# A change to a kernel

A Trainium2 kernel in raw Bass. Each change is traced through the code before it is run; then its result is given, and at the end why.

## The inputs

From the reference program:

~~~python
kernel_name = 'mk_recurrent_d1_jaxref_r4_a17ca3'
~~~

The reference program's inputs, by name, type and shape:

~~~text
L0_attn_x: float32 [4, 1024, 256]
L0_attn_Wq: float32 [256, 256]
L0_attn_Wk: float32 [256, 128]
L0_attn_Wv: float32 [256, 128]
L0_attn_Wo: float32 [256, 256]
L0_attn_lambda_q1: float32 [8]
L0_attn_lambda_k1: float32 [8]
L0_attn_lambda_q2: float32 [8]
L0_attn_lambda_k2: float32 [8]
L0_attn_rms_w: float32 [16]
L0_ffn_router_W: float32 [2, 256, 6]
L0_ffn_router_b: float32 [2, 6]
L0_ffn_gate_bias: float32 [2, 6]
L0_ffn_exp_Wup: float32 [6, 256, 256]
L0_ffn_exp_bup: float32 [6, 256]
L0_ffn_exp_Wg: float32 [6, 256, 256]
L0_ffn_exp_bg: float32 [6, 256]
L0_ffn_exp_Wdown: float32 [6, 256, 256]
L0_ffn_exp_bdown: float32 [6, 256]
L0_ffn_share_Wup: float32 [256, 512]
L0_ffn_share_bup: float32 [512]
L0_ffn_share_Wg: float32 [256, 256]
L0_ffn_share_bg: float32 [256]
L0_ffn_share_Wdown: float32 [256, 256]
L0_ffn_share_bdown: float32 [256]
L0_ffn_norm_w: float32 [2, 256]
~~~

## The kernel

This version passes the check below. Parts that the changes do not touch are left out, as marked.

~~~python
from contextlib import ExitStack
import math
import numpy as np
import concourse.bass as bass
from concourse import mybir
F32 = mybir.dt.float32
F32R = mybir.dt.float32r
BF16 = mybir.dt.bfloat16
ALU = mybir.AluOpType
ACT = mybir.ActivationFunctionType
AX = mybir.AxisListType.X
P = 128
B, T, E = 4, 1024, 256
N = B * T
KT = E // P
C = 512
TB = C // P
NCH = N // C
NQ, NK, KVH, HD = 32, 16, 8, 8
VD = 2 * HD
MAPS = NQ // KVH
UNITS = B * KVH
NEXP, NSH, LAYERS = 6, 2, 2
NE = NEXP + NSH
A_STEPS, B_STEPS, C_STEPS, D_STEPS = 38, 10, 66, 6
LAMBDA_INIT = 0.8 - 0.6 * math.exp(-0.3 * 12)
SCALE = HD ** -0.5
NEG = -1e30
SQ_MAX = 2.0 ** 64
ZROWS = 96
SROWS = ZROWS + 2
GROUPS = [(h, j) for h in range(2) for j in range(4 * (h + 1))]
JOBS = MAPS * len(GROUPS)
MAXP = [(i, 0, mp) for i in range(4) for mp in range(2)] + \
       [(i, p, mp) for i in range(4, 8) for p in range(2) for mp in range(2)]
MAXA = 8
LEAD = 42
PRING = 8
SHIFT_B_AT, OT_B_AT, OT_A_AT, SHIFT_A_AT = 9, 12, 24, 27
OT_EVAC_B_AT, OT_EVAC_A_AT = 2, 18
VALUES_AT = 1
W_UP, W_GATE, W_DOWN, NW = 0, NE, NE + NEXP + 1, NE + 2 * (NEXP + 1)
class Steps:
    def __init__(self, eng, sem):
        self.eng, self.sem, self.base, self.n = eng, sem, 0, 0
    def done(self, ins):
        self.n += 1
        ins.then_inc(self.sem, 1)
    def wait(self):
        self.eng.wait_ge(self.sem, self.base + self.n)
# ... lines 51 to 53 left out
    def leave(self, turns):
        assert self.n == self.per, (self.n, self.per)
        self.base, self.n = self.start + turns * self.per, 0
def build(nc, t, out):
    with ExitStack() as ctx:
        def sb(name, shape, dt=F32):
            return ctx.enter_context(nc.sbuf_tensor(name, shape, dt))
        def sem(name):
            return ctx.enter_context(nc.semaphore(name))
        def dram(name, shape, dt=F32):
            return nc.dram_tensor(name, shape, dt).ap()
# ... lines 65 to 67 left out
        x_scr = dram("x_scr", (NCH, P, KT, C))
        a_scr = dram("a_scr", (UNITS, 2 * TB, P, 2 * VD))
        WH = sb("WH", [P, NW, 512], F32R)
        WL = sb("WL", [P, NW, 512], F32R)
# ... lines 72 to 84 left out
        wT = sb("wT", [32, 2, C], F32R)
        whl = sb("whl", [32, 16, 32], F32R)
        selw = sb("selw", [32, NEXP, P], F32R)
        bdr = sb("bdr", [32, 2, E], F32R)
# ... lines 89 to 101 left out
        (lamv, lamp, lams, lame, lamneg, sgn, bup, bg, bds, nw, rmsw, mv, bst, rst, epsn) = carve(small, [
            (4, HD), (2, HD), (2,), (2,), (1,), (1,), (NE, KT), (NEXP + 1, KT), (KT,), (LAYERS, KT), (1,),
            (TB, 2), (TB, 6), (TB,), (1,)])
        qhl, khl = carve(rbuf, [(2, 2, 2, C), (2, 2, C)])
        xin, xst, cosT, sinT, ropeA, ropeB, roped, vst = carve(fbuf, [
            (2, TB, E), (KT, C), (T,), (T,), (C,), (C,), (C,), (TB, P)])
# ... lines 108 to 114 left out
        xh, xl, hh, hl, uh, ul = carve(rbuf, [(2, KT, C), (2, KT, C), (KT, C), (KT, C), (2, KT, C), (2, KT, C)])
        h32, su, ysb, sq, rs, xc = carve(fbuf, [(2, KT, C), (2, KT, C), (KT, C), (KT, C), (C,), (2, KT, C)])
# ... lines 117 to 133 left out
        (rb, gb, upper, thr, lgt, gg, biased, cmp, r1, r2, sel, wgt, rsum, bdst) = carve32([
            (LAYERS, NEXP), (LAYERS, NEXP), (NEXP, NEXP), (NEXP,), (16, 32), (16, NEXP), (16, NEXP),
            (16, NEXP, NEXP), (16, NEXP), (16, NEXP), (16, NEXP), (16, NEXP), (16,), (E,)])
        lgT = cmp.rearrange("p a b c -> p (a b c)")[:, 0:C]
        ps = ctx.enter_context(nc.psum_tensor("ps", [P, 8, 512], F32))
# ... lines 139 to 163 left out
        b_ot_out, b_ot_turned, b_ot_read, b_attn = (
            sem("b_ot_out"), sem("b_ot_turned"), sem("b_ot_read"), sem("b_attn"))
        b_attn_out = [sem(f"b_attn_out{h}") for h in range(2)]
        a_x_out = sem("a_x_out")
        c_xin = [sem(f"c_xin{h}") for h in range(2)]
        c_xout = sem("c_xout")
        c_xh, c_xl, c_up, c_h, c_hl = sem("c_xh"), sem("c_xl"), sem("c_up"), sem("c_h"), sem("c_hl")
        c_gate, c_silu, c_wb, c_u = sem("c_gate"), sem("c_silu"), sem("c_wb"), sem("c_u")
        c_uh, c_ul, c_down, c_y, c_sq = sem("c_uh"), sem("c_ul"), sem("c_down"), sem("c_y"), sem("c_sq")
        c_ms, c_ln, c_rs, c_xnew = sem("c_ms"), sem("c_ln"), sem("c_rs"), sem("c_xnew")
        c_logits, c_logits_read, c_lg, c_re, c_wT = (
            sem("c_logits"), sem("c_logits_read"), sem("c_lg"), sem("c_re"), sem("c_wT"))
        d_gin = sem("d_gin")
# ... lines 177 to 181 left out
        N_CONSTS = 23
        FFN_W_STEPS = 2 * NW + 2
        @block.sync
        def _(sp):
# ... lines 186 to 219 left out
            def stores(b, h):
                c1 = 2 * b + h + 1
                sp.wait_ge(a_xt, KT * c1)
                sp.dma_start(x_scr[c1 - 1], xst).then_inc(a_x_out, 16)
                sp.wait_ge(a_split, 3 * c1)
                t0 = C * h
                for a in range(2):
                    for part in range(2):
                        d = q_scr[part].rearrange("(d a) (b g) m t -> a d b (g m) t", a=2, b=B)
                        sp.dma_start(d[a, :, b, :, t0:t0 + C].bitcast(F32),
                                     qhl[:, h, a, part].bitcast(F32)).then_inc(a_qk_out[h], 16)
                for part in range(2):
                    d = k_scr[:, part].rearrange("d (b g) s t -> d b (g s) t", b=B)
                    sp.dma_start(d[:, b, :, t0:t0 + C].bitcast(F32),
                                 khl[:, h, part].bitcast(F32)).then_inc(a_qk_out[h], 16)
                sp.wait_ge(a_vst, c1)
                for k in range(TB):
                    d = v_scr[b, :, t0 + k * P:t0 + (k + 1) * P, :].rearrange("g p d -> p g d")
                    sp.dma_start(d, vst[:, k].rearrange("p (g d) -> p g d", g=KVH)).then_inc(a_v_out, 16)
# ... lines 239 to 267 left out
            def store_attn(u, h):
                sp.wait_ge(b_attn, 2 * u + h + 1)
                sp.dma_start(a_scr[u, TB * h:TB * (h + 1)].rearrange("k p d -> p k d"),
                             attn_st[:, h]).then_inc(b_attn_out[h], 16)
# ... lines 272 to 292 left out
            unit(UNITS - 1, 1, False, True)
            store_attn(UNITS - 1, 1)
            total = LAYERS * NCH
            sp.wait_ge(a_x_out, 16 * NCH)
            sp.wait_ge(b_exp, JOBS * UNITS)
            sp.wait_ge(b_pv, JOBS * UNITS)
            sp.wait_ge(b_ot_turned, 2 * UNITS)
            for h in range(2):
                sp.wait_ge(b_attn_out[h], 16 * UNITS)
            def load_state(c, x, par):
                sp.dma_start(xc[:, par], x_scr[x]).then_inc(c_xin[par], 16)
            def c_turn(cc, par):
                sp.wait_ge(c_xout, 16 * cc)
                sp.wait_ge(c_y, 2 * cc + 2)
                load_state(cc + 2, (cc + 2) % NCH, par)
                sp.wait_ge(c_xnew, 2 * cc + 2)
                sp.dma_start(x_scr[cc % NCH], ysb).then_inc(c_xout, 16)
            load_state(0, 0, 0)
            load_state(1, 1, 1)
            with sp.Fori(0, total // 2 - 1) as i:
                c_turn(2 * i, 0)
                c_turn(2 * i + 1, 1)
            for cc in range(total - 2, total):
                sp.wait_ge(c_xnew, 2 * cc + 2)
                sp.dma_start(x_scr[cc % NCH], ysb).then_inc(c_xout, 16)
            sp.wait_ge(c_xout, 16 * total)
            xr = t["L0_attn_x"].rearrange("b (h k p) e -> (b h) p k e", h=2, p=P)
            ov = out.rearrange("b (h k p) e -> (b h) p k e", h=2, p=P)
            av = a_scr.rearrange("(b g) (h k) p d -> b h g p k d", b=B, h=2)
# ... lines 322 to 324 left out
            def d_chunk(b, h, first):
                c = 2 * b + h
                if not first:
                    sp.wait_ge(d_turned, c)
                d_load(b, h)
                if not first:
                    sp.wait_ge(d_silu, KT * c)
                sp.dma_start(gT, x_scr[c]).then_inc(d_gin, 16)
                if not first:
                    sp.wait_ge(d_out, 16 * c)
                sp.dma_start(xres, xr[c]).then_inc(d_in, 16)
                sp.wait_ge(d_fin, 2 * c + 2)
                sp.dma_start(ov[c], xres).then_inc(d_out, 16)
# ... lines 338 to 416 left out
        def _(pe):
# ... lines 418 to 456 left out
            ST, MX, OT, TR = 0, 2, 6, 7
# ... lines 458 to 551 left out
            HB, ZB, YB, WB, LB = 0, 2, 4, 6, 7
# ... lines 553 to 556 left out
            def product(o, w, m, hi, lo, start, stop):
                n = 0
                for k in range(KT):
                    cols = slice(E * k + P * m, E * k + P * (m + 1))
                    for ww, xx in ((WH, hi), (WL, hi), (WH, lo)):
                        ins = pe.matmul(o, ww[:, w, cols], xx[:, k], start=(start and n == 0),
                                        stop=(stop and n == 3 * KT - 1))
                        n += 1
                return ins
            def up(cc, e, par, first=False):
                G = NE * cc + e
                if e == 0:
                    pe.wait_ge(c_xl, KT * (cc + 1))
                for m in range(KT):
                    if not first:
                        pe.wait_ge(c_h, 4 * G - 4 + 2 * m + 2)
                    product(ps[:, HB + m], W_UP + e, m, xh[:, par], xl[:, par], True, True).then_inc(c_up, 1)
            def gate(cc, e, first=False):
                G = NE * cc + e
                pe.wait_ge(c_hl, 2 * G + 2)
                for m in range(KT):
                    if not first:
                        pe.wait_ge(c_silu, 2 * G - 2 + m + 1)
                    product(ps[:, ZB + m], W_GATE + min(e, NEXP), m, hh, hl, True, True).then_inc(c_gate, 1)
            def down(cc, d, par, first_chunk=False):
                D = (NEXP + 1) * cc + d
                dp = (par + d) % 2
                if d == 0:
                    if not first_chunk:
                        pe.wait_ge(c_y, 2 * cc)
                    for m in range(KT):
                        for part in range(2):
                            pe.matmul(ps[:, YB + m], bdr[:, part, P * m:P * (m + 1)], wT[:, par],
                                      start=(part == 0), stop=False)
                pe.wait_ge(c_ul, 2 * D + 2)
                for m in range(KT):
                    ins = product(ps[:, YB + m], W_DOWN + d, m, uh[:, dp], ul[:, dp], False, d == NEXP)
                ins.then_inc(c_down, 1)
            def expert_weight(cc, e, par, first=False):
                if e == 0:
                    pe.wait_ge(c_wT, cc + 1)
                if not first:
                    pe.wait_ge(c_u, 2 * (NE * cc + (e if e else -1)))
                pe.matmul(ps[:, WB], selw[:, e], wT[:, par], start=True, stop=True).then_inc(c_wb, 1)
            def route(cc, par):
                pe.wait_ge(c_xin[par], 16 * (cc // 2 + 1))
                for k in range(KT):
                    ins = pe.matmul(ps[0:32, LB, :], rw[:, k, :], xc[:, par, k], start=(k == 0), stop=(k == KT - 1))
                ins.then_inc(c_logits, 1)
            def mean_square(cc):
                pe.wait_ge(c_sq, 2 * cc + 2)
                for m in range(KT):
                    ins = pe.matmul(ps[:, LB], meanw[:, :], sq[:, m], start=(m == 0), stop=(m == KT - 1))
                ins.then_inc(c_ms, 1)
            def chunk(cc, par, first, last):
                for e in range(NE):
                    if e == 4 and not last:
                        if not first:
                            pe.wait_ge(c_ln, cc)
                        route(cc + 1, 1 - par)
                    if e < NE - 1:
                        up(cc, e + 1, par)
                    elif not last:
                        up(cc + 1, 0, 1 - par)
                    if e == 0:
                        if not first:
                            down(cc - 1, NEXP, 1 - par)
                    elif e != NE - 1:
                        down(cc, e - 1, par, first)
                    if e < NE - 1:
                        gate(cc, e + 1)
                    elif not last:
                        gate(cc + 1, 0)
                    if e + 1 < NEXP:
                        expert_weight(cc, e + 1, par)
                    elif e == NE - 1 and not last:
                        expert_weight(cc + 1, 0, 1 - par)
                    if e == 2 and not first:
                        pe.wait_ge(c_logits_read, cc + 1)
                        mean_square(cc - 1)
            route(0, 0)
            up(0, 0, 0, True)
            gate(0, 0, True)
# ... lines 640 to 644 left out
                chunk(2 * i + 2, 0, False, False)
            chunk(total - 1, 1, False, True)
            down(total - 1, NEXP, 1)
            pe.wait_ge(c_ln, total - 1)
            mean_square(total - 1)
            pe.wait_ge(c_ln, total)
            pe.wait_ge(c_y, 2 * total)
            def d_chunk(c, first):
                pe.wait_ge(d_an, c + 1)
                if not first:
                    pe.wait_ge(d_aT, 2 * c)
                for m in range(KT):
                    for k in range(TB):
                        last = pe.transpose(ps[:, m, k * P:(k + 1) * P], ain[:, k, m * P:(m + 1) * P], ident[:, :])
                last.then_inc(d_turned, 1)
                pe.wait_ge(d_aT, 2 * c + 2)
                if not first:
                    pe.wait_ge(d_s, 2 * c)
                for m in range(KT):
                    for k in range(KT):
                        last = pe.matmul(ps[:, 2 + m], wo[:, k, m * P:(m + 1) * P], aT[:, k],
                                         start=(k == 0), stop=(k == KT - 1))
                last.then_inc(d_proj, 1)
                pe.wait_ge(d_s, 2 * c + 2)
                if not first:
                    pe.wait_ge(d_fin, 2 * c)
                for k in range(TB):
                    for m in range(KT):
                        last = pe.transpose(ps[:, 4 + k // 2, (k % 2) * E + m * P:(k % 2) * E + (m + 1) * P],
                                            sT[:, m, k * P:(k + 1) * P], ident[:, :])
                last.then_inc(d_back, 1)
# ... lines 676 to 680 left out
        def _(act):
# ... lines 682 to 684 left out
            def proj_chunk(b, h, first):
# ... lines 686 to 688 left out
                act.wait_ge(a_transposed, c + 1)
                if not first:
                    act.wait_ge(a_proj_v, c)
                    act.wait_ge(a_x_out, 16 * c)
                for m in range(KT):
                    act.copy(xst[:, m], ps[:, m]).then_inc(a_xt, 1)
                act.wait_ge(a_proj_v, c + 1)
                if not first:
                    act.wait_ge(a_v_out, 16 * TB * c)
                act.copy(vst.rearrange("p k n -> p (k n)"), ps[:, 6]).then_inc(a_vst, 1)
            proj_chunk(0, 0, True)
            proj_chunk(0, 1, False)
            with act.Fori(1, B) as b:
                proj_chunk(b, 0, False)
                proj_chunk(b, 1, False)
            act.wait_ge(a_split, 3 * NCH)
            act.wait_ge(a_v_out, 16 * TB * NCH)
            act.wait_ge(a_transposed, NCH)
            def ot_evacuate(u, h):
                act.wait_ge(b_pv, JOBS * u + (16 if h == 0 else JOBS))
                if not (isinstance(u, int) and u == 0 and h == 0):
                    act.wait_ge(b_ot_turned, 2 * u + h)
                act.copy(otsb, ps[:, 6]).then_inc(b_ot_out, 1)
            def unit(u, par, first):
                for s in range(JOBS):
                    (h, j), m = GROUPS[s // MAPS], s % MAPS
                    act.wait_ge(b_scores, JOBS * u + s + 1)
                    if m == 0 and not (first and s < PRING):
                        act.wait_ge(b_pv, JOBS * u + s - MAPS)
                    t0 = max(0, P * j - C * h)
                    act.activation(probs[:, s % PRING, t0:C], ps[:, s % 2, t0:C], ACT.Exp, scale=SCALE
                                   ).then_inc(b_exp, 1)
                    if s == OT_EVAC_B_AT and not first:
                        ot_evacuate(u - 1, 1)
                    if s == OT_EVAC_A_AT:
                        ot_evacuate(u, 0)
# ... lines 725 to 732 left out
            act.wait_ge(ffn_w_ready, FFN_W_STEPS)
            def split_x(cc, par, first):
                act.wait_ge(c_xin[par], 16 * (cc // 2 + 1))
                if not first:
                    act.wait_ge(c_up, 2 * NE * (cc - 1))
                for k in range(KT):
                    act.copy(xh[:, par, k], xc[:, par, k]).then_inc(c_xh, 1)
            def hidden(cc, e, m, gp, first=0):
                G = NE * cc + e
                act.wait_ge(c_up, 2 * G + m + 1)
                if first < 1 and m == 0:
                    act.wait_ge(c_gate, 2 * G)
                act.activation(hh[:, m], ps[:, m], ACT.Identity, bias=bup[:, e, m:m + 1]).then_inc(c_h, 1)
                if first < 1:
                    act.wait_ge(c_u, 2 * (G - 2) + m + 1)
                act.activation(h32[:, gp, m], ps[:, m], ACT.Identity, bias=bup[:, e, m:m + 1]).then_inc(c_h, 1)
            def chunk(cc, par, first, last):
                for e in range(NE):
                    G = NE * cc + e
                    for m in range(KT):
                        act.wait_ge(c_gate, 2 * G + m + 1)
                        if e == 0:
                            if not first:
                                act.wait_ge(c_u, 2 * G - 1 + m)
                        elif not (first and e == 1):
                            act.wait_ge(c_ul, 2 * ((NEXP + 1) * cc + e - 1) - 1 + m)
                        act.activation(su[:, e % 2, m], ps[:, 2 + m], ACT.Silu,
                                       bias=bg[:, min(e, NEXP), m:m + 1]).then_inc(c_silu, 1)
                    for m in range(KT):
                        if e < NE - 1:
                            hidden(cc, e + 1, m, (e + 1) % 2, first=1 if (first and e == 0) else 0)
                        elif not last:
                            hidden(cc + 1, 0, m, 0)
                        if e != NEXP:
                            d = min(e, NEXP)
                            D = (NEXP + 1) * cc + d
                            act.wait_ge(c_u, 2 * G + m + 1)
                            if m == 0 and not (first and d < 2):
                                act.wait_ge(c_down, D - 1)
                            act.copy(uh[:, (par + d) % 2, m], su[:, e % 2, m]).then_inc(c_uh, 1)
                    if e == 1 and not first:
                        square(cc - 1, False)
                    if e == 3:
                        if not first:
                            inv_rms(cc - 1)
                        if not last:
                            split_x(cc + 1, 1 - par, first)
                    if e == 5 and not last:
                        route_exp(cc + 1)
            def square(cc, first):
                for m in range(KT):
                    act.wait_ge(c_y, 2 * cc + m + 1)
                    act.activation(sq[:, m], ysb[:, m], ACT.Square).then_inc(c_sq, 1)
            def inv_rms(cc):
                act.wait_ge(c_ms, cc + 1)
                act.activation(rs, ps[:, 7], ACT.Ln, bias=epsn).then_inc(c_ln, 1)
                act.wait_ge(c_ln, cc + 1)
                act.activation(rs, rs, ACT.Exp, scale=-0.5).then_inc(c_rs, 1)
            def route_exp(cc):
                act.wait_ge(c_lg, cc + 1)
                act.activation(wgt, gg, ACT.Exp).then_inc(c_re, 1)
            split_x(0, 0, True)
            route_exp(0)
            for m in range(KT):
                hidden(0, 0, m, 0, first=1)
            chunk(0, 0, True, False)
            total = LAYERS * NCH
            with act.Fori(0, total // 2 - 1) as i:
# ... lines 801 to 805 left out
            def d_chunk(c, first):
                act.wait_ge(d_ss, c + 1)
                act.activation(dsd, dss, ACT.Sqrt).then_inc(d_sd, 1)
                act.wait_ge(d_turned, c + 1)
                if not first:
                    act.wait_ge(d_proj, c)
                for m in range(KT):
                    act.copy(aT[:, m], ps[:, m]).then_inc(d_aT, 1)
                if not first:
                    act.wait_ge(d_s, 2 * c)
                act.wait_ge(d_gin, 16 * (c + 1))
                for m in range(KT):
                    act.activation(sgT[:, m], gT[:, m], ACT.Silu).then_inc(d_silu, 1)
            act.wait_ge(c_xnew, 2 * total)
            d_chunk(0, True)
            with act.Fori(1, NCH) as c:
                d_chunk(c, False)
        @block.vector
        def _(dve):
            st = Steps(dve, dve_step)
            def go(ins):
                st.done(ins)
                st.wait()
# ... lines 829 to 898 left out
            TR = 7
# ... lines 900 to 975 left out
            dve.wait_ge(b_ot_turned, 2 * UNITS)
            def split_x(cc, par):
                for k in range(KT):
                    dve.wait_ge(c_xh, KT * cc + k + 1)
                    dve.tensor_tensor(xl[:, par, k], xc[:, par, k], xh[:, par, k].bitcast(F32), ALU.subtract
                                      ).then_inc(c_xl, 1)
            def hidden_low(cc, e, m, gp):
                G = NE * cc + e
                dve.wait_ge(c_h, 4 * G + 2 * m + 2)
                dve.tensor_tensor(hl[:, m], h32[:, gp, m], hh[:, m].bitcast(F32), ALU.subtract).then_inc(c_hl, 1)
            def gated(cc, e, m):
                G = NE * cc + e
                dve.wait_ge(c_silu, 2 * G + m + 1)
                s = su[:, e % 2, m]
                if e < NEXP:
                    go(dve.tensor_tensor(s, s, h32[:, e % 2, m], ALU.mult))
                    dve.wait_ge(c_wb, NEXP * cc + e + 1)
                    dve.tensor_tensor(s, s, ps[:, 6], ALU.mult).then_inc(c_u, 1)
                elif e == NEXP:
                    dve.tensor_tensor(s, s, h32[:, e % 2, m], ALU.mult).then_inc(c_u, 1)
                else:
                    go(dve.tensor_tensor(s, s, h32[:, e % 2, m], ALU.mult))
                    dve.tensor_tensor(s, s, su[:, 0, m], ALU.add).then_inc(c_u, 1)
            def u_low(cc, e, m, par):
                d = min(e, NEXP)
                D = (NEXP + 1) * cc + d
                dve.wait_ge(c_uh, 2 * D + m + 1)
                dve.tensor_tensor(ul[:, (par + d) % 2, m], su[:, e % 2, m], uh[:, (par + d) % 2, m].bitcast(F32),
                                  ALU.subtract).then_inc(c_ul, 1)
            def residual(cc, par, first):
                if not first:
                    dve.wait_ge(c_xout, 16 * cc)
                dve.wait_ge(c_down, (NEXP + 1) * (cc + 1))
                for m in range(KT):
                    dve.scalar_tensor_tensor(ysb[:, m], ps[:, 4 + m], bds[:, m:m + 1], xc[:, par, m], ALU.add, ALU.add
                                             ).then_inc(c_y, 1)
            def new_x(cc, layer):
                dve.wait_ge(c_rs, cc + 1)
                for m in range(KT):
                    w = nw[:, layer, m:m + 1] if isinstance(layer, int) else \
                        nw.rearrange("p j k -> p (j k)")[:, bass.ds(layer * KT + m, 1)]
                    dve.scalar_tensor_tensor(ysb[:, m], ysb[:, m], w, rs, ALU.mult, ALU.mult).then_inc(c_xnew, 1)
            def lay(v, layer):
                return v[:, layer] if isinstance(layer, int) else \
                    v.rearrange("p j k -> p (j k)")[:, bass.ds(layer * NEXP, NEXP)]
            def route_a(cc):
                dve.wait_ge(c_logits, cc + 1)
                dve.tensor_copy(lgT, ps[0:32, 7]).then_inc(c_logits_read, 1)
            def route_b(cc, layer):
                dve.wait_ge(c_logits_read, cc + 1)
                go(dve.transpose(lgt.rearrange("p a b -> p (a b)"), lgT))
                lg = lgt[:, :, 0:NEXP] if isinstance(layer, int) and layer == 0 else \
                    (lgt[:, :, NEXP:2 * NEXP] if isinstance(layer, int) else lgt[:, :, bass.ds(layer * NEXP, NEXP)])
                go(dve.tensor_tensor(gg, lg, lay(rb, layer).unsqueeze(1).broadcast_to((32, 16, NEXP)), ALU.add))
                go(dve.tensor_tensor(biased, gg, lay(gb, layer).unsqueeze(1).broadcast_to((32, 16, NEXP)), ALU.add))
                go(dve.tensor_tensor(cmp, biased.unsqueeze(2).broadcast_to((32, 16, NEXP, NEXP)),
                                     biased.unsqueeze(3).broadcast_to((32, 16, NEXP, NEXP)), ALU.is_gt))
                go(dve.tensor_tensor(cmp, cmp, upper.unsqueeze(1).broadcast_to((32, 16, NEXP, NEXP)), ALU.mult))
                st.done(dve.tensor_reduce(r1, cmp, AX, ALU.add))
                go(dve.tensor_reduce(r2, cmp.rearrange("p n e j -> p n j e"), AX, ALU.add))
                go(dve.tensor_tensor(r1, r1, r2, ALU.subtract))
                go(dve.tensor_tensor(sel, r1, thr.unsqueeze(1).broadcast_to((32, 16, NEXP)), ALU.is_lt))
                st.done(dve.tensor_tensor(gg, gg, sel, ALU.mult))
                go(dve.tensor_scalar(r1, sel, -NEG, NEG, ALU.mult, ALU.add))
                go(dve.tensor_tensor(gg, gg, r1, ALU.add))
                go(dve.tensor_reduce(rsum, gg, AX, ALU.max))
                dve.tensor_tensor(gg, gg, rsum.unsqueeze(2).broadcast_to((32, 16, NEXP)), ALU.subtract
                                  ).then_inc(c_lg, 1)
            def route_c(cc, par):
                dve.wait_ge(c_re, cc + 1)
                go(dve.tensor_reduce(rsum, wgt, AX, ALU.add))
                go(dve.reciprocal(rsum, rsum))
                go(dve.tensor_tensor(wgt, wgt, rsum.unsqueeze(2).broadcast_to((32, 16, NEXP)), ALU.mult))
                go(dve.tensor_copy(whl[:, :, 0:NEXP], wgt))
                go(dve.tensor_tensor(whl[:, :, NEXP:2 * NEXP], wgt, whl[:, :, 0:NEXP].bitcast(F32), ALU.subtract))
                go(dve.transpose(lgT, whl[:, :, :].rearrange("p a b -> p (a b)").bitcast(F32)))
                dve.tensor_copy(wT[:, par], lgT).then_inc(c_wT, 1)
            def chunk(cc, par, first, last, layer_now, layer_next):
                for e in range(NE):
                    gated(cc, e, 0)
                    for m in range(KT):
                        if e < NE - 1:
                            hidden_low(cc, e + 1, m, (e + 1) % 2)
                        elif not last:
                            hidden_low(cc + 1, 0, m, 0)
                    gated(cc, e, 1)
                    if e != NEXP:
                        for m in range(KT):
                            u_low(cc, e, m, par)
                    if e == 0 and not first:
                        residual(cc - 1, 1 - par, False)
                    if e == 4:
                        if not first:
                            new_x(cc - 1, layer_now)
                        if not last:
                            route_a(cc + 1)
                    if e == 5 and not last:
                        route_b(cc + 1, layer_next)
                        split_x(cc + 1, 1 - par)
                    if e == 6 and not last:
                        route_c(cc + 1, 1 - par)
            split_x(0, 0)
            dve.wait_ge(ffn_w_ready, FFN_W_STEPS)
            route_a(0)
            route_b(0, 0)
            route_c(0, 0)
            for m in range(KT):
                hidden_low(0, 0, m, 0)
            total = LAYERS * NCH
            chunk(0, 0, True, False, 0, 0)
            with dve.Fori(0, total // 2 - 1) as i:
# ... lines 1087 to 1089 left out
                st.leave(total // 2 - 1)
            chunk(total - 1, 1, False, True, LAYERS - 1, None)
            residual(total - 1, 1, False)
            new_x(total - 1, LAYERS - 1)
            def d_chunk(c, first):
                dve.wait_ge(d_in, 16 * (KVH + 1) * (c + 1))
                af = ain.rearrange("p k n -> p (k n)")
                a16 = ain.rearrange("p k (h d) -> p (k h) d", d=VD)
                go(dve.tensor_scalar(dsq, af, SQ_MAX, -SQ_MAX, ALU.min, ALU.max))
                go(dve.scalar_tensor_tensor(dsq, dsq, 2.0 ** -8, dsq, ALU.mult, ALU.mult))
                go(dve.tensor_reduce(dss, dsq.rearrange("p (n d) -> p n d", d=VD), AX, ALU.add))
                st.done(dve.tensor_scalar(dfin, dss, SQ_MAX * SQ_MAX * 2.0 ** -8, None, ALU.is_lt))
                dve.tensor_scalar(dss, dss, 2.0 ** -8 / VD, 1e-6 * 2.0 ** -16, ALU.mult, ALU.add
                                  ).then_inc(d_ss, 1)
                dve.wait_ge(d_sd, c + 1)
                go(dve.reciprocal(dsd, dsd))
                go(dve.scalar_tensor_tensor(dsd, dsd, 2.0 ** -8, dfin, ALU.mult, ALU.mult))
                dve.tensor_tensor(a16, a16, dsd.unsqueeze(2).broadcast_to((P, TB * 16, VD)), ALU.mult
                                  ).then_inc(d_an, 1)
                dve.wait_ge(d_proj, c + 1)
                if not first:
                    dve.wait_ge(d_back, c)
                for m in range(KT):
                    dve.wait_ge(d_silu, 2 * c + m + 1)
                    dve.tensor_tensor(sT[:, m], ps[:, 2 + m], sgT[:, m], ALU.mult).then_inc(d_s, 1)
                dve.wait_ge(d_back, c + 1)
                xf = xres.rearrange("p k n -> p (k n)")
                dve.tensor_tensor(xf[:, 0:C], xf[:, 0:C], ps[:, 4], ALU.add).then_inc(d_fin, 1)
                dve.tensor_tensor(xf[:, C:2 * C], xf[:, C:2 * C], ps[:, 5], ALU.add).then_inc(d_fin, 1)
            d_chunk(0, True)
# ... lines 1120 to 1123 left out
_INS = ["L0_attn_x", "L0_attn_Wq", "L0_attn_Wk", "L0_attn_Wv", "L0_attn_Wo",
# ... lines 1125 to 1141 left out
def kernel(**inputs):
# ... lines 1143 to 1146 left out
    for name, a in [(n, inputs[n]) for n in _INS] + list(shape_constants().items()):
        a = np.ascontiguousarray(a)
        arrays["in_" + name] = a
        aps[name] = nc.dram_tensor("in_" + name, a.shape, mybir.dt.from_np(a.dtype), kind="ExternalInput").ap()
    out = nc.dram_tensor("out_x", (B, T, E), F32, kind="ExternalOutput").ap()
# ... lines 1152 to 1155 left out
~~~

## The check

Each version is built for the chip and then run in the instruction-level simulator with its race detector on. The run must end, and the outputs must be finite and agree with the reference within bounds. A version can fail by a data race, a semaphore race, a deadlock, NaN or inf, wrong values, a read of memory that it has not written, or a refusal by the build. The simulator fills memory that was never written with NaN and refuses most reads of bytes that still belong to an earlier tile.

## Change 1, to the kernel above

~~~diff
--- before.py
+++ after.py
@@ -164,13 +164,13 @@
         b_ot_out, b_ot_turned, b_ot_read, b_attn = (
             sem("b_ot_out"), sem("b_ot_turned"), sem("b_ot_read"), sem("b_attn"))
         b_attn_out = [sem(f"b_attn_out{h}") for h in range(2)]
-        a_x_out = sem("a_x_out")
+        x_stored = sem("x_stored")
         c_xin = [sem(f"c_xin{h}") for h in range(2)]
-        c_xout = sem("c_xout")
-        c_xh, c_xl, c_up, c_h, c_hl = sem("c_xh"), sem("c_xl"), sem("c_up"), sem("c_h"), sem("c_hl")
+        c_xh, c_xl, c_up, c_h32, c_hl = (
+            sem("c_xh"), sem("c_xl"), sem("c_up"), sem("c_h32"), sem("c_hl"))
         c_gate, c_silu, c_wb, c_u = sem("c_gate"), sem("c_silu"), sem("c_wb"), sem("c_u")
         c_uh, c_ul, c_down, c_y, c_sq = sem("c_uh"), sem("c_ul"), sem("c_down"), sem("c_y"), sem("c_sq")
-        c_ms, c_ln, c_rs, c_xnew = sem("c_ms"), sem("c_ln"), sem("c_rs"), sem("c_xnew")
+        c_ms, c_msread, c_ln, c_rs, c_xnew = sem("c_ms"), sem("c_msread"), sem("c_ln"), sem("c_rs"), sem("c_xnew")
         c_logits, c_logits_read, c_lg, c_re, c_wT = (
             sem("c_logits"), sem("c_logits_read"), sem("c_lg"), sem("c_re"), sem("c_wT"))
         d_gin = sem("d_gin")
@@ -220,7 +220,7 @@
             def stores(b, h):
                 c1 = 2 * b + h + 1
                 sp.wait_ge(a_xt, KT * c1)
-                sp.dma_start(x_scr[c1 - 1], xst).then_inc(a_x_out, 16)
+                sp.dma_start(x_scr[c1 - 1], xst).then_inc(x_stored, 16)
                 sp.wait_ge(a_split, 3 * c1)
                 t0 = C * h
                 for a in range(2):
@@ -293,7 +293,7 @@
             unit(UNITS - 1, 1, False, True)
             store_attn(UNITS - 1, 1)
             total = LAYERS * NCH
-            sp.wait_ge(a_x_out, 16 * NCH)
+            sp.wait_ge(x_stored, 16 * NCH)
             sp.wait_ge(b_exp, JOBS * UNITS)
             sp.wait_ge(b_pv, JOBS * UNITS)
             sp.wait_ge(b_ot_turned, 2 * UNITS)
@@ -302,11 +302,11 @@
             def load_state(c, x, par):
                 sp.dma_start(xc[:, par], x_scr[x]).then_inc(c_xin[par], 16)
             def c_turn(cc, par):
-                sp.wait_ge(c_xout, 16 * cc)
+                sp.wait_ge(x_stored, 16 * (NCH + cc))
                 sp.wait_ge(c_y, 2 * cc + 2)
                 load_state(cc + 2, (cc + 2) % NCH, par)
                 sp.wait_ge(c_xnew, 2 * cc + 2)
-                sp.dma_start(x_scr[cc % NCH], ysb).then_inc(c_xout, 16)
+                sp.dma_start(x_scr[cc % NCH], ysb).then_inc(x_stored, 16)
             load_state(0, 0, 0)
             load_state(1, 1, 1)
             with sp.Fori(0, total // 2 - 1) as i:
@@ -314,8 +314,8 @@
                 c_turn(2 * i + 1, 1)
             for cc in range(total - 2, total):
                 sp.wait_ge(c_xnew, 2 * cc + 2)
-                sp.dma_start(x_scr[cc % NCH], ysb).then_inc(c_xout, 16)
-            sp.wait_ge(c_xout, 16 * total)
+                sp.dma_start(x_scr[cc % NCH], ysb).then_inc(x_stored, 16)
+            sp.wait_ge(x_stored, 16 * (NCH + total))
             xr = t["L0_attn_x"].rearrange("b (h k p) e -> (b h) p k e", h=2, p=P)
             ov = out.rearrange("b (h k p) e -> (b h) p k e", h=2, p=P)
             av = a_scr.rearrange("(b g) (h k) p d -> b h g p k d", b=B, h=2)
@@ -569,7 +569,7 @@
                     pe.wait_ge(c_xl, KT * (cc + 1))
                 for m in range(KT):
                     if not first:
-                        pe.wait_ge(c_h, 4 * G - 4 + 2 * m + 2)
+                        pe.wait_ge(c_h32, 2 * G - 1 + m)
                     product(ps[:, HB + m], W_UP + e, m, xh[:, par], xl[:, par], True, True).then_inc(c_up, 1)
             def gate(cc, e, first=False):
                 G = NE * cc + e
@@ -578,16 +578,16 @@
                     if not first:
                         pe.wait_ge(c_silu, 2 * G - 2 + m + 1)
                     product(ps[:, ZB + m], W_GATE + min(e, NEXP), m, hh, hl, True, True).then_inc(c_gate, 1)
-            def down(cc, d, par, first_chunk=False):
+            def down_bias(cc, par, first=False):
+                if not first:
+                    pe.wait_ge(c_y, 2 * cc)
+                for m in range(KT):
+                    for part in range(2):
+                        pe.matmul(ps[:, YB + m], bdr[:, part, P * m:P * (m + 1)], wT[:, par],
+                                  start=(part == 0), stop=False)
+            def down(cc, d, par):
                 D = (NEXP + 1) * cc + d
                 dp = (par + d) % 2
-                if d == 0:
-                    if not first_chunk:
-                        pe.wait_ge(c_y, 2 * cc)
-                    for m in range(KT):
-                        for part in range(2):
-                            pe.matmul(ps[:, YB + m], bdr[:, part, P * m:P * (m + 1)], wT[:, par],
-                                      start=(part == 0), stop=False)
                 pe.wait_ge(c_ul, 2 * D + 2)
                 for m in range(KT):
                     ins = product(ps[:, YB + m], W_DOWN + d, m, uh[:, dp], ul[:, dp], False, d == NEXP)
@@ -610,19 +610,19 @@
                 ins.then_inc(c_ms, 1)
             def chunk(cc, par, first, last):
                 for e in range(NE):
-                    if e == 4 and not last:
-                        if not first:
-                            pe.wait_ge(c_ln, cc)
-                        route(cc + 1, 1 - par)
                     if e < NE - 1:
                         up(cc, e + 1, par)
                     elif not last:
                         up(cc + 1, 0, 1 - par)
-                    if e == 0:
+                    if e == 0 and not first:
+                        down(cc - 1, NEXP, 1 - par)
+                    if e == 1:
+                        down_bias(cc, par, first)
                         if not first:
-                            down(cc - 1, NEXP, 1 - par)
-                    elif e != NE - 1:
-                        down(cc, e - 1, par, first)
+                            pe.wait_ge(c_logits_read, cc + 1)
+                            mean_square(cc - 1)
+                    if e > 1:
+                        down(cc, e - 2, par)
                     if e < NE - 1:
                         gate(cc, e + 1)
                     elif not last:
@@ -631,9 +631,10 @@
                         expert_weight(cc, e + 1, par)
                     elif e == NE - 1 and not last:
                         expert_weight(cc + 1, 0, 1 - par)
-                    if e == 2 and not first:
-                        pe.wait_ge(c_logits_read, cc + 1)
-                        mean_square(cc - 1)
+                    if e == 2 and not last:
+                        if not first:
+                            pe.wait_ge(c_msread, cc)
+                        route(cc + 1, 1 - par)
             route(0, 0)
             up(0, 0, 0, True)
             gate(0, 0, True)
@@ -645,9 +646,7 @@
                 chunk(2 * i + 2, 0, False, False)
             chunk(total - 1, 1, False, True)
             down(total - 1, NEXP, 1)
-            pe.wait_ge(c_ln, total - 1)
             mean_square(total - 1)
-            pe.wait_ge(c_ln, total)
             pe.wait_ge(c_y, 2 * total)
             def d_chunk(c, first):
                 pe.wait_ge(d_an, c + 1)
@@ -689,7 +688,7 @@
                 act.wait_ge(a_transposed, c + 1)
                 if not first:
                     act.wait_ge(a_proj_v, c)
-                    act.wait_ge(a_x_out, 16 * c)
+                    act.wait_ge(x_stored, 16 * c)
                 for m in range(KT):
                     act.copy(xst[:, m], ps[:, m]).then_inc(a_xt, 1)
                 act.wait_ge(a_proj_v, c + 1)
@@ -737,15 +736,25 @@
                     act.wait_ge(c_up, 2 * NE * (cc - 1))
                 for k in range(KT):
                     act.copy(xh[:, par, k], xc[:, par, k]).then_inc(c_xh, 1)
-            def hidden(cc, e, m, gp, first=0):
+            def hidden(cc, e, gp, first=False):
                 G = NE * cc + e
-                act.wait_ge(c_up, 2 * G + m + 1)
-                if first < 1 and m == 0:
-                    act.wait_ge(c_gate, 2 * G)
-                act.activation(hh[:, m], ps[:, m], ACT.Identity, bias=bup[:, e, m:m + 1]).then_inc(c_h, 1)
-                if first < 1:
-                    act.wait_ge(c_u, 2 * (G - 2) + m + 1)
-                act.activation(h32[:, gp, m], ps[:, m], ACT.Identity, bias=bup[:, e, m:m + 1]).then_inc(c_h, 1)
+                for m in range(KT):
+                    act.wait_ge(c_up, 2 * G + m + 1)
+                    if not first and m == 0:
+                        act.wait_ge(c_gate, 2 * G)
+                    act.activation(hh[:, m], ps[:, m], ACT.Identity, bias=bup[:, e, m:m + 1])
+                    if not first:
+                        act.wait_ge(c_u, 2 * (G - 2) + m + 1)
+                    act.activation(h32[:, gp, m], ps[:, m], ACT.Identity, bias=bup[:, e, m:m + 1]
+                                   ).then_inc(c_h32, 1)
+            def split_u(cc, d, par, first):
+                e = d if d < NEXP else NE - 1
+                D = (NEXP + 1) * cc + d
+                for m in range(KT):
+                    act.wait_ge(c_u, 2 * (NE * cc + e) + m + 1)
+                    if m == 0 and not (first and d < 2):
+                        act.wait_ge(c_down, D - 1)
+                    act.copy(uh[:, (par + d) % 2, m], su[:, e % 2, m]).then_inc(c_uh, 1)
             def chunk(cc, par, first, last):
                 for e in range(NE):
                     G = NE * cc + e
@@ -758,34 +767,30 @@
                             act.wait_ge(c_ul, 2 * ((NEXP + 1) * cc + e - 1) - 1 + m)
                         act.activation(su[:, e % 2, m], ps[:, 2 + m], ACT.Silu,
                                        bias=bg[:, min(e, NEXP), m:m + 1]).then_inc(c_silu, 1)
-                    for m in range(KT):
-                        if e < NE - 1:
-                            hidden(cc, e + 1, m, (e + 1) % 2, first=1 if (first and e == 0) else 0)
-                        elif not last:
-                            hidden(cc + 1, 0, m, 0)
-                        if e != NEXP:
-                            d = min(e, NEXP)
-                            D = (NEXP + 1) * cc + d
-                            act.wait_ge(c_u, 2 * G + m + 1)
-                            if m == 0 and not (first and d < 2):
-                                act.wait_ge(c_down, D - 1)
-                            act.copy(uh[:, (par + d) % 2, m], su[:, e % 2, m]).then_inc(c_uh, 1)
                     if e == 1 and not first:
                         square(cc - 1, False)
-                    if e == 3:
+                    if e < NE - 1:
+                        hidden(cc, e + 1, (e + 1) % 2, first=first and e == 0)
+                    elif not last:
+                        hidden(cc + 1, 0, 0)
+                    if e == 5:
                         if not first:
                             inv_rms(cc - 1)
                         if not last:
-                            split_x(cc + 1, 1 - par, first)
-                    if e == 5 and not last:
-                        route_exp(cc + 1)
+                            route_exp(cc + 1)
+                    elif e == 6:
+                        split_u(cc, 5, par, first)
+                    else:
+                        split_u(cc, min(e, NEXP), par, first)
+                    if e == 3 and not last:
+                        split_x(cc + 1, 1 - par, first)
             def square(cc, first):
                 for m in range(KT):
                     act.wait_ge(c_y, 2 * cc + m + 1)
                     act.activation(sq[:, m], ysb[:, m], ACT.Square).then_inc(c_sq, 1)
             def inv_rms(cc):
-                act.wait_ge(c_ms, cc + 1)
-                act.activation(rs, ps[:, 7], ACT.Ln, bias=epsn).then_inc(c_ln, 1)
+                act.wait_ge(c_msread, cc + 1)
+                act.activation(rs, rs, ACT.Ln, bias=epsn).then_inc(c_ln, 1)
                 act.wait_ge(c_ln, cc + 1)
                 act.activation(rs, rs, ACT.Exp, scale=-0.5).then_inc(c_rs, 1)
             def route_exp(cc):
@@ -793,8 +798,7 @@
                 act.activation(wgt, gg, ACT.Exp).then_inc(c_re, 1)
             split_x(0, 0, True)
             route_exp(0)
-            for m in range(KT):
-                hidden(0, 0, m, 0, first=1)
+            hidden(0, 0, 0, first=True)
             chunk(0, 0, True, False)
             total = LAYERS * NCH
             with act.Fori(0, total // 2 - 1) as i:
@@ -979,10 +983,12 @@
                     dve.wait_ge(c_xh, KT * cc + k + 1)
                     dve.tensor_tensor(xl[:, par, k], xc[:, par, k], xh[:, par, k].bitcast(F32), ALU.subtract
                                       ).then_inc(c_xl, 1)
-            def hidden_low(cc, e, m, gp):
+            def hidden_low(cc, e):
                 G = NE * cc + e
-                dve.wait_ge(c_h, 4 * G + 2 * m + 2)
-                dve.tensor_tensor(hl[:, m], h32[:, gp, m], hh[:, m].bitcast(F32), ALU.subtract).then_inc(c_hl, 1)
+                for m in range(KT):
+                    dve.wait_ge(c_h32, 2 * G + m + 1)
+                    dve.tensor_tensor(hl[:, m], h32[:, e % 2, m], hh[:, m].bitcast(F32), ALU.subtract
+                                      ).then_inc(c_hl, 1)
             def gated(cc, e, m):
                 G = NE * cc + e
                 dve.wait_ge(c_silu, 2 * G + m + 1)
@@ -996,19 +1002,23 @@
                 else:
                     go(dve.tensor_tensor(s, s, h32[:, e % 2, m], ALU.mult))
                     dve.tensor_tensor(s, s, su[:, 0, m], ALU.add).then_inc(c_u, 1)
-            def u_low(cc, e, m, par):
-                d = min(e, NEXP)
+            def u_low(cc, d, par):
+                e = d if d < NEXP else NE - 1
                 D = (NEXP + 1) * cc + d
-                dve.wait_ge(c_uh, 2 * D + m + 1)
-                dve.tensor_tensor(ul[:, (par + d) % 2, m], su[:, e % 2, m], uh[:, (par + d) % 2, m].bitcast(F32),
-                                  ALU.subtract).then_inc(c_ul, 1)
+                for m in range(KT):
+                    dve.wait_ge(c_uh, 2 * D + m + 1)
+                    dve.tensor_tensor(ul[:, (par + d) % 2, m], su[:, e % 2, m], uh[:, (par + d) % 2, m].bitcast(F32),
+                                      ALU.subtract).then_inc(c_ul, 1)
             def residual(cc, par, first):
                 if not first:
-                    dve.wait_ge(c_xout, 16 * cc)
+                    dve.wait_ge(x_stored, 16 * (NCH + cc))
                 dve.wait_ge(c_down, (NEXP + 1) * (cc + 1))
                 for m in range(KT):
                     dve.scalar_tensor_tensor(ysb[:, m], ps[:, 4 + m], bds[:, m:m + 1], xc[:, par, m], ALU.add, ALU.add
                                              ).then_inc(c_y, 1)
+            def keep_mean_square(cc):
+                dve.wait_ge(c_ms, cc + 1)
+                dve.tensor_copy(rs, ps[:, 7]).then_inc(c_msread, 1)
             def new_x(cc, layer):
                 dve.wait_ge(c_rs, cc + 1)
                 for m in range(KT):
@@ -1021,26 +1031,31 @@
             def route_a(cc):
                 dve.wait_ge(c_logits, cc + 1)
                 dve.tensor_copy(lgT, ps[0:32, 7]).then_inc(c_logits_read, 1)
-            def route_b(cc, layer):
-                dve.wait_ge(c_logits_read, cc + 1)
-                go(dve.transpose(lgt.rearrange("p a b -> p (a b)"), lgT))
-                lg = lgt[:, :, 0:NEXP] if isinstance(layer, int) and layer == 0 else \
-                    (lgt[:, :, NEXP:2 * NEXP] if isinstance(layer, int) else lgt[:, :, bass.ds(layer * NEXP, NEXP)])
-                go(dve.tensor_tensor(gg, lg, lay(rb, layer).unsqueeze(1).broadcast_to((32, 16, NEXP)), ALU.add))
-                go(dve.tensor_tensor(biased, gg, lay(gb, layer).unsqueeze(1).broadcast_to((32, 16, NEXP)), ALU.add))
-                go(dve.tensor_tensor(cmp, biased.unsqueeze(2).broadcast_to((32, 16, NEXP, NEXP)),
-                                     biased.unsqueeze(3).broadcast_to((32, 16, NEXP, NEXP)), ALU.is_gt))
-                go(dve.tensor_tensor(cmp, cmp, upper.unsqueeze(1).broadcast_to((32, 16, NEXP, NEXP)), ALU.mult))
-                st.done(dve.tensor_reduce(r1, cmp, AX, ALU.add))
-                go(dve.tensor_reduce(r2, cmp.rearrange("p n e j -> p n j e"), AX, ALU.add))
-                go(dve.tensor_tensor(r1, r1, r2, ALU.subtract))
-                go(dve.tensor_tensor(sel, r1, thr.unsqueeze(1).broadcast_to((32, 16, NEXP)), ALU.is_lt))
-                st.done(dve.tensor_tensor(gg, gg, sel, ALU.mult))
-                go(dve.tensor_scalar(r1, sel, -NEG, NEG, ALU.mult, ALU.add))
-                go(dve.tensor_tensor(gg, gg, r1, ALU.add))
-                go(dve.tensor_reduce(rsum, gg, AX, ALU.max))
-                dve.tensor_tensor(gg, gg, rsum.unsqueeze(2).broadcast_to((32, 16, NEXP)), ALU.subtract
-                                  ).then_inc(c_lg, 1)
+            def route_b(cc, layer, part):
+                if part == 0:
+                    dve.wait_ge(c_logits_read, cc + 1)
+                    go(dve.transpose(lgt.rearrange("p a b -> p (a b)"), lgT))
+                    lg = lgt[:, :, 0:NEXP] if isinstance(layer, int) and layer == 0 else \
+                        (lgt[:, :, NEXP:2 * NEXP] if isinstance(layer, int)
+                         else lgt[:, :, bass.ds(layer * NEXP, NEXP)])
+                    go(dve.tensor_tensor(gg, lg, lay(rb, layer).unsqueeze(1).broadcast_to((32, 16, NEXP)), ALU.add))
+                    go(dve.tensor_tensor(biased, gg, lay(gb, layer).unsqueeze(1).broadcast_to((32, 16, NEXP)),
+                                         ALU.add))
+                elif part == 1:
+                    go(dve.tensor_tensor(cmp, biased.unsqueeze(2).broadcast_to((32, 16, NEXP, NEXP)),
+                                         biased.unsqueeze(3).broadcast_to((32, 16, NEXP, NEXP)), ALU.is_gt))
+                    go(dve.tensor_tensor(cmp, cmp, upper.unsqueeze(1).broadcast_to((32, 16, NEXP, NEXP)), ALU.mult))
+                    st.done(dve.tensor_reduce(r1, cmp, AX, ALU.add))
+                    go(dve.tensor_reduce(r2, cmp.rearrange("p n e j -> p n j e"), AX, ALU.add))
+                else:
+                    go(dve.tensor_tensor(r1, r1, r2, ALU.subtract))
+                    go(dve.tensor_tensor(sel, r1, thr.unsqueeze(1).broadcast_to((32, 16, NEXP)), ALU.is_lt))
+                    st.done(dve.tensor_tensor(gg, gg, sel, ALU.mult))
+                    go(dve.tensor_scalar(r1, sel, -NEG, NEG, ALU.mult, ALU.add))
+                    go(dve.tensor_tensor(gg, gg, r1, ALU.add))
+                    go(dve.tensor_reduce(rsum, gg, AX, ALU.max))
+                    dve.tensor_tensor(gg, gg, rsum.unsqueeze(2).broadcast_to((32, 16, NEXP)), ALU.subtract
+                                      ).then_inc(c_lg, 1)
             def route_c(cc, par):
                 dve.wait_ge(c_re, cc + 1)
                 go(dve.tensor_reduce(rsum, wgt, AX, ALU.add))
@@ -1053,34 +1068,38 @@
             def chunk(cc, par, first, last, layer_now, layer_next):
                 for e in range(NE):
                     gated(cc, e, 0)
-                    for m in range(KT):
-                        if e < NE - 1:
-                            hidden_low(cc, e + 1, m, (e + 1) % 2)
-                        elif not last:
-                            hidden_low(cc + 1, 0, m, 0)
+                    if e < NE - 1:
+                        hidden_low(cc, e + 1)
+                    elif not last:
+                        hidden_low(cc + 1, 0)
                     gated(cc, e, 1)
-                    if e != NEXP:
-                        for m in range(KT):
-                            u_low(cc, e, m, par)
-                    if e == 0 and not first:
-                        residual(cc - 1, 1 - par, False)
-                    if e == 4:
-                        if not first:
+                    if e == 6:
+                        u_low(cc, 5, par)
+                    elif e != 5:
+                        u_low(cc, min(e, NEXP), par)
+                    if not first:
+                        if e == 0:
+                            residual(cc - 1, 1 - par, False)
+                        if e == 1:
+                            keep_mean_square(cc - 1)
+                        if e == 6:
                             new_x(cc - 1, layer_now)
-                        if not last:
+                    if not last:
+                        if e == 2:
                             route_a(cc + 1)
-                    if e == 5 and not last:
-                        route_b(cc + 1, layer_next)
-                        split_x(cc + 1, 1 - par)
-                    if e == 6 and not last:
-                        route_c(cc + 1, 1 - par)
+                        if e in (2, 3, 4):
+                            route_b(cc + 1, layer_next, e - 2)
+                        if e == 5:
+                            split_x(cc + 1, 1 - par)
+                        if e == 6:
+                            route_c(cc + 1, 1 - par)
             split_x(0, 0)
             dve.wait_ge(ffn_w_ready, FFN_W_STEPS)
             route_a(0)
-            route_b(0, 0)
+            for part in range(3):
+                route_b(0, 0, part)
             route_c(0, 0)
-            for m in range(KT):
-                hidden_low(0, 0, m, 0)
+            hidden_low(0, 0)
             total = LAYERS * NCH
             chunk(0, 0, True, False, 0, 0)
             with dve.Fori(0, total // 2 - 1) as i:
@@ -1090,6 +1109,7 @@
                 st.leave(total // 2 - 1)
             chunk(total - 1, 1, False, True, LAYERS - 1, None)
             residual(total - 1, 1, False)
+            keep_mean_square(total - 1)
             new_x(total - 1, LAYERS - 1)
             def d_chunk(c, first):
                 dve.wait_ge(d_in, 16 * (KVH + 1) * (c + 1))
~~~

### Trace

1. Hunks in order.
- Semaphores: `a_x_out` and `c_xout` become `x_stored`; `c_h` becomes `c_h32`; `c_msread` is new.
- SP: phase A stores, `c_turn`, the last stores and their waits use `x_stored`, offset by 16*NCH.
- PE: `up` waits on `c_h32`. The bias matmuls move to `down_bias` at e=1 (banks 4, 5). `down` lags two steps. `mean_square` moves to e=1 and `route` to e=2 (bank 7). Two `c_ln` waits go.
- ACT: `hidden` loops over m and its `hh` write has no increment. `split_u` is separate, with d=5 at e=6. `inv_rms` is at e=5 and reads `rs`. `square` precedes `hidden`.
- DVE: `hidden_low` and `u_low` are looped; `keep_mean_square` copies bank 7 to `rs`; `route_b` is in three parts at e=2,3,4; `new_x` moves to e=6.

2. Can two increments of `x_stored` meet one wait? In phase A ACT overwrites `xst` for c only after `x_stored` reaches 16*c, and SP stores only after `a_xt` reaches KT*c1, so stores go one at a time to 128. In phase C store cc follows `c_xnew` 2*cc+2, and that follows `residual(cc)`, which waits for 16*(8+cc): all earlier stores. cc=0 waits 128, cc=1 144, cc=15 368; the end waits 384 = 16*(8+16). One store is in flight at any time, which also meets the DMA page's warning about shared semaphores.

3. `c_h32`: G=0 yields 1, 2; G=1 yields 3, 4. `up` for G waits 2*G-1+m: G=1 waits 1, 2; G=127 waits 253, 254, the reads of G-1. `hidden_low` waits 2*G+m+1. Does that cover `hh`, which no longer increments? `hh[:, m]` is issued on ACT directly before the `h32` activation that increments. The Trainium skill (PSUM page) calls the ScalarE queue strict FIFO with engine-attached updates firing on completion. It does not spell out that the later completion covers the earlier write, but the engine is one in-order pipeline; this is the thinnest edge so far.

4. Reuse of `hh` and `h32`. `hidden` waits `c_gate` 2*G, except for G=0 and G=1 of the first chunk. For G=1 the preceding Silu loop waited `c_gate` 2, so gate(0) has finished, and gate(0) itself waited `c_hl`. `h32[1]` has no earlier reader there. For G=2, `c_u` 1 and 2 cover `gated(0)`. `hl` is safe, as DVE writes it after `c_h32`, which follows `c_gate`.

5. Does delaying d=5 lose `su[1]`? Expert 5 writes it, `split_u(5)` reads it at e=6, and Silu of e=7 overwrites it after `c_ul` 2*(7cc+6)-1+m = 14cc+11+m, which is exactly D=7cc+5. e=6 waits 14cc+9+m (D=4). e=0 waits for `c_u` of the previous e=7, which reads `su[0]`. The orders of `c_uh` and `c_ul` stay d=0..6. `uh` slots alternate, since there are seven per chunk; `c_down` D-1 covers d-2.

6. Deadlock from the lagged `down`? At PE e=2 `down(0)` needs `u_low(0)`, DVE e=0. ACT e=2 `split_u(2)` needs `c_down` 7cc+1, from PE e=2, after `up(3)`, which `hidden(3)` needs first. At PE e=7 `up(next,0)` needs `hidden(7)` (ACT e=6), then `down(5)` needs `u_low(5)` at DVE e=6, which needs `split_u(5)` after `hidden(7)`; `up(7)` was PE e=6. `split_u(6)` at ACT e=7 needs `c_down` from `down(4)`, PE e=6. At the next e=0 `down(6)` needs DVE e=7. No cycle.

7. Bias and residual. `residual(cc-1)` at DVE e=0 waits 7*cc downs, the last at PE e=0. `down_bias` at PE e=1 waits `c_y` 2*cc, so banks 4 and 5 have been read before `start=True`. `wT[par]` is rewritten by `route_c` a full chunk later, after DVE waited on `c_down`; ordered.

8. Bank 7. `mean_square(cc-1)` waits `c_logits_read` cc+1, that is `route_a(cc)`, and `c_sq` 2*cc. DVE e=1 waits `c_ms` cc, copies, and raises `c_msread` to cc. `route(cc+1)` at PE e=2 waits `c_msread` cc, then `route_a(cc+1)` reads. For cc=1: 2, 2, 1, 1. For cc=0 `route(1)` has no such wait, but `gate(1)` waited `c_hl`, which DVE raised after `route_a(0)`. At the end `mean_square(15)` lost its `c_ln` wait; `c_sq` 32 follows `c_y` 32, which DVE issues after `keep_mean_square(14)`. The last chunk waits `c_logits_read` 16; routes 0..15 give 16.

9. Is PE blocked at e=1 by `square`? ACT e=1: Silu(1) needs gate(1) of PE e=0, then `square` needs `c_y` from DVE e=0. That needs `split_u(0)` and `down(6)`, both earlier. `route` at e=2 needs `c_xin`: SP loads cc+1 after `c_y` 2*cc and the store of cc-2, whose `new_x` ran in chunk cc-1 at e=6. Free.

10. `rs`: who writes first? `keep_mean_square` on DVE, then ACT Ln after `c_msread`, then Exp after `c_ln`, then `new_x` after `c_rs`. The next keep follows `new_x` on DVE. The copy from PSUM to SBUF is fp32, 512 wide, legal for VectorE. `sq` is rewritten after the `inv_rms` of the previous chunk, which waited `c_msread`, so PE has read it.

11. `route_b` split: `lgT` aliases `cmp`. Part 0 transposes `lgT` out before part 1 writes `cmp`; nothing between e=2 and e=4 touches `cmp`, `gg`, `biased`, `r1` or `r2`. Part 1 ends with `go`, so both reduces are waited for. ACT `route_exp` at e=5 waits `c_lg` cc+2, raised at DVE e=4; `route_c` at e=6 waits `c_re`. The number of `st` increments per chunk is unchanged, so the assertion in `leave` keeps its count. `enter` is left out.

12. `split_x(cc+1)` at ACT e=3 waits `c_up` 2*NE*cc, all readers of the old slot; DVE e=5 waits `c_xh`; PE e=7 waits `c_xl`. At the tail, phase D transposes into banks 0 and 1 follow `d_an`, which DVE issues after `new_x(15)` waited `c_rs`, hence after all ACT reads. The removed `c_ln` wait is replaced by that chain.

13. Weighing: no fault was found. The riskiest new access is DVE's read of `hh` without its own increment, closed by `c_h32` on the next ACT instruction in FIFO order. The second is bank 7, closed by `pe.wait_ge(c_msread, cc)`. The forecast is a pass.

Verdict before the run: it passes the check (chance of passing: 85 in 100).

### Result

The version passed the check.

## Why change 1 passed

A near version failed with a data race:

~~~text
PsumBankConflict: PSUM bank conflict (core 0): DVE READ(ps) and the earlier Activation READ(ps) both use PSUM bank 0, partitions 0-31, and nothing orders them: the earlier instruction is Activation instruction #1638 and engine DVE is only synchronized with Activation instructions through #1637.
Prior Instruction I-5260 : ACT Activation out=[dt.float32@fbuf_set:[[8704, 128], [1, 512]]] in=[dt.float32@ps_set:[[4096, 128], [1, 512]], dt.float32@small_set+54:[[512, 128], [1, 1]], 1, 0] func=ActivationFunctionType.Identity  update:S[c_h32]++1
[cut]
~~~

From that version to this one:

~~~diff
--- before.py
+++ after.py
@@ -167,6 +167,6 @@
         x_stored = sem("x_stored")
         c_xin = [sem(f"c_xin{h}") for h in range(2)]
-        c_xh, c_xl, c_up, c_hh, c_h32, c_hl = (
-            sem("c_xh"), sem("c_xl"), sem("c_up"), sem("c_hh"), sem("c_h32"), sem("c_hl"))
+        c_xh, c_xl, c_up, c_h32, c_hl = (
+            sem("c_xh"), sem("c_xl"), sem("c_up"), sem("c_h32"), sem("c_hl"))
         c_gate, c_silu, c_wb, c_u = sem("c_gate"), sem("c_silu"), sem("c_wb"), sem("c_u")
         c_uh, c_ul, c_down, c_y, c_sq = sem("c_uh"), sem("c_ul"), sem("c_down"), sem("c_y"), sem("c_sq")
@@ -743,5 +743,5 @@
                     if not first and m == 0:
                         act.wait_ge(c_gate, 2 * G)
-                    act.activation(hh[:, m], ps[:, m], ACT.Identity, bias=bup[:, e, m:m + 1]).then_inc(c_hh, 1)
+                    act.activation(hh[:, m], ps[:, m], ACT.Identity, bias=bup[:, e, m:m + 1])
                     if not first:
                         act.wait_ge(c_u, 2 * (G - 2) + m + 1)
@@ -987,11 +987,10 @@
                 G = NE * cc + e
                 for m in range(KT):
-                    dve.wait_ge(c_hh, 2 * G + m + 1)
-                    dve.scalar_tensor_tensor(hl[:, m], ps[:, m], bup[:, e, m:m + 1], hh[:, m].bitcast(F32),
-                                             ALU.add, ALU.subtract).then_inc(c_hl, 1)
+                    dve.wait_ge(c_h32, 2 * G + m + 1)
+                    dve.tensor_tensor(hl[:, m], h32[:, e % 2, m], hh[:, m].bitcast(F32), ALU.subtract
+                                      ).then_inc(c_hl, 1)
             def gated(cc, e, m):
                 G = NE * cc + e
                 dve.wait_ge(c_silu, 2 * G + m + 1)
-                dve.wait_ge(c_h32, 2 * G + m + 1)
                 s = su[:, e % 2, m]
                 if e < NEXP:
~~~

The easiest place to break is banks 0 and 1. ACT reads `ps[:, m]` twice in `hidden`, first into `hh`, then into `h32`, and DVE forms `hl` from the result. `dve.wait_ge(c_h32, 2 * G + m + 1)` is met only by the second activation, and `dve.tensor_tensor(hl[:, m], h32[:, e % 2, m], hh[:, m].bitcast(F32), ALU.subtract` takes both inputs from SBUF. DVE therefore opens neither bank in `hidden_low`.

The near version waited on `c_hh`, raised by the first activation, and read `ps[:, m]` itself while the second was free to run. Its message names DVE READ(ps) against Activation READ(ps) on bank 0. The prior instruction I-5260 carries `S[c_h32]++1`; DVE was synchronized only through #1637, one before #1638.

The deciding rule is in the message and on the PSUM page: two engines may not use one bank and quadrant at once, reads against reads included. That page reports `PSUM_COLLISION` for ScalarE and VectorE reads on trn2; the near version on a chip is not run.

The kernel before the change was protected by `dve.wait_ge(c_h, 4 * G + 2 * m + 2)`, which counts both activations, and by the same SBUF subtraction.

`hh` has lost its own increment. Its write precedes the incrementing activation on ACT's strict FIFO queue, and the checker accepted that order.

The trace in hindsight. Step 3 decided it: it tied DVE's `hl` to `c_h32`, the increment of the second activation. For DVE it argued only about the `hh` bytes; the bank that ACT and DVE would share was never named, so the near version's hazard was closed by the right line but not seen.

Step 1 is false at "Two `c_ln` waits go": three go from PE, with values cc, total - 1 and total.

Step 8's end value of `c_sq`, 32, rests on a closing `square` call in left-out ACT lines. The pass settles, for the checker, the doubt about `hh` in step 3, the `x_stored` counts and the bank 7 order.

To carry over. When a change lets a second engine start after the first of two PSUM reads by another engine, check whether that engine reads the same bank and quadrant itself: two reads conflict too, so they must be ordered, for example by a wait that counts the last PSUM access.
